# A change to a kernel

A Trainium2 kernel in raw Bass. Each change is traced through the code before it is run; then its result is given, and at the end why.

## The kernel

This version passes the check below. Parts that the changes do not touch are left out, as marked.

~~~python
from contextlib import ExitStack
import concourse.bass as bass
from concourse import mybir
ALU = mybir.AluOpType
ACT = mybir.ActivationFunctionType
AX = mybir.AxisListType
F32 = mybir.dt.float32
BF16 = mybir.dt.bfloat16
U8 = mybir.dt.uint8
MASKED = -1.0e30
LN_EPS = 1e-5
WINDOW = 64
QK_SCALE = 8.0
def has(k, count):
    return not isinstance(k, int) or 0 <= k < count
def need(eng, sem, value):
    if not isinstance(value, int) or value > 0:
        eng.wait_ge(sem, value)
def sweep(eng, body, first, last, steady, pairs):
    for k in range(first, steady):
        body(k, k % 2, k // 2)
    with eng.Fori(0, pairs) as p:
        for i in (steady, steady + 1):
            body(p * 2 + i, i % 2, p + i // 2)
    for k in range(steady + 2 * pairs, last + 1):
        body(k, k % 2, k // 2)
class Core:
    def __init__(self, nc, ctx, B, T, D, M):
        self.nc, self.sems = nc, []
        self.B, self.T, self.D, self.M = B, T, D, M
        self.x = self.sb(ctx, "x_all", [T, B, D])
        self.y = self.sb(ctx, "y_all", [T, B, D])
        self.hT = self.sb(ctx, "hT_all", [D, B, T])
        self.kT1 = self.sb(ctx, "kT1_all", [D, B, M])
        self.v1 = self.sb(ctx, "v1_all", [M, B, D])
        self.eye = self.sb(ctx, "eye", [128, 128])
        self.half = self.sb(ctx, "half", [128, 32])
        self.st = self.sb(ctx, "st_all", [T, B, 6])
        self.mv = self.sb(ctx, "mv_all", [T, B, 2])
        self.rs = self.sb(ctx, "rs_all", [T, B])
        self.bank = [ctx.enter_context(nc.psum_tensor(f"bank{i}", [128, 512], F32)) for i in range(8)]
    def sb(self, ctx, name, shape, dt=F32):
        return ctx.enter_context(self.nc.sbuf_tensor(name, shape, dt))
    def sem(self, name):
        self.sems.append(self.nc.alloc_semaphore(name=name))
        return self.sems[-1]
    def end_stage(self, ctx):
        self.nc.clear_and_free_semaphores(self.sems)
        self.sems = []
        self.nc.all_engine_barrier()
        ctx.close()
def on_rows(vector, rows):
    return bass.AP(vector.tensor, vector.offset, [[0, rows], *vector.ap])
def cross_attention_0(core, dram):
    nc, B, T, D, M = core.nc, core.B, core.T, core.D, core.M
    DK = 64
    H = dram["WqT0"].shape[1] // DK
    C = H // 2
    G = 4
    NG = H // G
    E = DK + 1
    SCALE = float(DK) ** 0.5
    x, y, hT, eye = core.x, core.y, core.hT, core.eye
    pj, ps, pt, pv = core.bank[0:2], core.bank[2:4], core.bank[4:6], core.bank[6:8]
    ctx = ExitStack()
    def sb(name, shape, dt=F32):
        return core.sb(ctx, "a_" + name, shape, dt)
    def sem(name):
        return core.sem("a_" + name)
    wq = sb("wq", [D, C, 128])
    wk = sb("wk", [D, C, 128])
    wv = sb("wv", [D, H * DK])
    wo = sb("wo", [128, C, D])
    bo = sb("bo", [T, D])
    wk1 = sb("wk1", [D, D])
    wv1 = sb("wv1", [D, D])
    bk1 = sb("bk1", [D, 1])
    bv1 = sb("bv1", [M, D])
    ctxT = sb("ctxT", [D, 2, M])
# ... lines 80 to 86 stand in the diff
    o = sb("o", [T, 2, H, DK])
    oT = sb("oT", [128, C, T])
    top = sb("top", [T, NG, G])
    rec = sb("rec", [T, 2, G])
    st = sb("st", [T, B, 6])
    mv = sb("mv", [T, B, 2])
    rs = sb("rs", [T, B])
    st1 = sb("st1", [T, 6])
    mv1 = sb("mv1", [T, 2])
    ve1 = sb("ve1", [T, 1])
    rs1 = sb("rs1", [T, 1])
    seen = sb("seen", [T, 2])
    x_loaded = sem("x_loaded")
    w_loaded = sem("w_loaded")
    unit_loaded = [sem("unit_loaded0"), sem("unit_loaded1")]
    filled = sem("filled")
    stats = sem("stats")
    varied = sem("varied")
    rooted = sem("rooted")
    normed = sem("normed")
    h_turned = sem("h_turned")
    hT_out = sem("hT_out")
# ... lines 109 to 115 stand in the diff
    s_gated = sem("s_gated")
    s_masked = sem("s_masked")
    s_topped = sem("s_topped")
    s_shifted = sem("s_shifted")
# ... lines 120 to 130 stand in the diff
        return k + 1, g + 2 - NG, 1 - par, hk + par
    with nc.Block() as block:
        @block.sync
        def _(sp):
            sp.dma_start(x[:, :, :], dram["x"].rearrange("b t d -> t b d")).then_inc(x_loaded, 16)
            sp.dma_start(eye[:, :], dram["eye"]).then_inc(x_loaded, 16)
            sp.dma_start(wk[:, :, :], dram["WkT0"].rearrange("d (c n) -> d c n", c=C)).then_inc(w_loaded, 16)
# ... lines 138 to 144 stand in the diff
            load(0, 0, 0)
            sp.dma_start(wv[:, :], dram["WvT0"]).then_inc(w_loaded, 16)
            sp.dma_start(wk1[:, :], dram["Wk1"]).then_inc(w_loaded, 16)
            sp.dma_start(wv1[:, :], dram["Wv1"]).then_inc(w_loaded, 16)
            sp.dma_start(bk1[:, :], dram["bk1"].rearrange("(d a) -> d a", a=1)).then_inc(w_loaded, 16)
            sp.dma_start(bv1[:, :], on_rows(dram["bv1"], M)).then_inc(w_loaded, 16)
            sp.dma_start(wo[:, :, :], dram["WoT0"].rearrange("(c n) d -> n c d", c=C)).then_inc(w_loaded, 16)
            sp.dma_start(bo[:, :], on_rows(dram["bo0"], T)).then_inc(w_loaded, 16)
            load(1, 1, 0)
            sweep(sp, load, 2, B - 1, 2, (B - 2) // 2)
# ... lines 155 to 163 stand in the diff
            pool.wait_ge(w_loaded, 16 * NW)
# ... lines 165 to 173 stand in the diff
            for i in range(B // 4):
# ... lines 175 to 198 stand in the diff
                                                 ACT.Copy).then_inc(v_out, 1)
                    if has(k, B):
# ... lines 201 to 210 stand in the diff
            dve.wait_ge(x_loaded, 32)
            for b in range(B):
                nc.vector.bn_stats(st[:, b, :], x[:, b, :]).then_inc(stats, 1)
            for b in range(B):
                dve.wait_ge(stats, b + 1)
                nc.vector.bn_aggr(mv[:, b, :], st[:, b, :]).then_inc(stats, 1)
            dve.wait_ge(stats, 2 * B)
            nc.vector.tensor_scalar(mv[:, :, 1], mv[:, :, 1], LN_EPS, None, ALU.add).then_inc(varied, 1)
            dve.wait_ge(rooted, 1)
            for b in range(B):
                nc.vector.tensor_scalar(y[:, b, :], x[:, b, :], mv[:, b, 0:1], rs[:, b:b + 1],
                                        ALU.subtract, ALU.mult).then_inc(normed, 1)
            dve.wait_ge(w_loaded, 16 * NW)
            dve.wait_ge(bo_added, 1)
# ... lines 225 to 246 stand in the diff
                        if g_ == 0:
                            need(dve, o_turned, b_ * 2 - 2)
                        src = pv[g_ % 2][:, 0:G * E].rearrange("t (h e) -> t h e", e=E)
                        nc.vector.reciprocal(rec[:, g_ % 2, :], src[:, :, DK]).then_inc(o_summed, 1)
                        dve.wait_ge(o_summed, b_ * NG + (g_ + 1))
# ... lines 252 to 284 stand in the diff
            for b in range(B):
                if b % 4 == 0:
                    need(pe, hT_out, b // 4 - 1)
                pe.wait_ge(normed, b + 1)
                t = nc.tensor.transpose(pj[b // 4 % 2][:, b % 4 * T:b % 4 * T + T], y[:, b, :], eye[:, :])
                if b % 4 == 3:
# ... lines 291 to 364 stand in the diff
    nc, B, T, D = core.nc, core.B, core.T, core.D
    hT, pj = core.hT, core.bank[0:2]
    turned, out = core.sem(name + "_turned"), core.sem(name + "_out")
    lo, hi = slice(0, D // 2), slice(D // 2, D)
    def on_tensor(pe):
        for b in range(B):
            if b % 4 == 0:
                need(pe, out, b // 4 - 1)
            if made is not None:
                pe.wait_ge(made, b + 1)
            t = nc.tensor.transpose(pj[b // 4 % 2][:, b % 4 * T:b % 4 * T + T], src[:, b, :], core.eye[:, :])
            if b % 4 == 3:
                t.then_inc(turned, 1)
    def on_scalar(act):
        for i in range(B // 4):
            act.wait_ge(turned, i + 1)
            bank = pj[i % 2][:, :].rearrange("d (b t) -> d b t", t=T)
            if shifted:
                nc.scalar.activation(hT[lo, 4 * i:4 * i + 4, :], bank[lo, :, :], ACT.Copy)
                nc.scalar.activation(hT[hi, 4 * i:4 * i + 4, 1:T], bank[hi, :, 0:T - 1], ACT.Copy).then_inc(out, 1)
            else:
                nc.scalar.activation(hT[:, 4 * i:4 * i + 4, :], bank, ACT.Copy).then_inc(out, 1)
    return on_tensor, on_scalar, out
def local_attention(core, dram, layer):
    nc, B, T, D = core.nc, core.B, core.T, core.D
    DH = 64
    F = dram["wqkv"].shape[2] // 3
    H = F // DH
    C = H // 2
    G, NG = 4, H // 4
    E = DH + 1
    y, hT, eye = core.y, core.hT, core.eye
    b_oT, b_v, b_o, b_q, b_k, b_p = (core.bank[i] for i in (0, 1, 2, 3, 4, 7))
    b_s = core.bank[5:7]
    ctx = ExitStack()
    def sb(name, shape, dt=F32):
        return core.sb(ctx, f"b{layer}_{name}", shape, dt)
    def sem(name):
        return core.sem(f"b{layer}_{name}")
    w = sb("w", [D, 3 * F])
    wo = sb("wo", [128, C, D])
    cos = sb("cos", [T, 2, DH])
    sin = sb("sin", [T, 2, DH])
    gain = sb("gain", [T, 2, DH])
    ta = sb("ta", [T, 2, DH])
    tb = sb("tb", [T, 2, DH])
    far = sb("far", [T, T])
    farb = sb("farb", [T, G, T], BF16)
    eyeb = sb("eyeb", [T, T], BF16)
    hs = sb("hs", [D, 2, T])
    raw = sb("raw", [T, 2, 2, H, DH])
    sq = sb("sq", [T, 2, H, DH])
    ss = sb("ss", [T, 2, 2, H])
    ri = sb("ri", [T, 2, 2, H])
    rot = sb("rot", [T, 2, 2, H, DH])
    tmp = sb("tmp", [T, 2, H, DH])
    v = sb("v", [T, 2, H, E])
    qT = sb("qT", [128, C, T])
    kz = sb("kz", [128, C, 2, T])
    p = sb("p", [T, NG, G, T])
    pT = sb("pT", [T, NG, G, T])
    top = sb("top", [T, NG, G])
    rec = sb("rec", [T, NG, G])
    o = sb("o", [T, 2, H, DH])
    oT = sb("oT", [128, C, T])
    loaded = sem("loaded")
    filled = sem("filled")
# ... lines 432 to 435 left out
    q_full, k_full, v_full = sem("q_full"), sem("k_full"), sem("v_full")
    qk_out, v_out = sem("qk_out"), sem("v_out")
# ... lines 438 to 441 left out
    s_full, s_topped, s_shifted, p_made = sem("s_full"), sem("s_topped"), sem("s_shifted"), sem("p_made")
    p_turned, pT_out = sem("p_turned"), sem("pT_out")
    o_full, o_summed, o_out = sem("o_full"), sem("o_summed"), sem("o_out")
    o_turned, oT_out = sem("o_turned"), sem("oT_out")
    out_full, y_made = sem("out_full"), sem("y_made")
    NL = 6
    STEPS = dict(first=-1, last=B + 1, steady=3, pairs=(B - 6) // 2)
    with nc.Block() as block:
        @block.sync
        def _(sp):
            sp.dma_start(w[:, :], dram["wqkv"][layer, :, :]).then_inc(loaded, 16)
            sp.dma_start(cos[:, :, :], dram["cos"]).then_inc(loaded, 16)
            sp.dma_start(sin[:, :, :], dram["sin"]).then_inc(loaded, 16)
            sp.dma_start(gain[:, :, :], on_rows(dram["qk_gain"][layer, :, :], T)).then_inc(loaded, 16)
            sp.dma_start(far[:, :], dram["far"]).then_inc(loaded, 16)
            sp.dma_start(wo[:, :, :], dram["wo"][layer, :, :].rearrange("(c n) d -> n c d", c=C)).then_inc(loaded, 16)
        @block.gpsimd
        def _(pool):
            nc.gpsimd.memset(hT[D // 2:D, :, 0:1], 0.0).then_inc(filled, 1)
            pool.wait_ge(filled, 1)
            nc.gpsimd.memset(v[:, :, :, DH:E], 1.0).then_inc(filled, 1)
            nc.gpsimd.memset(kz[:, :, :, :], 0.0).then_inc(filled, 1)
            pool.wait_ge(tables, 3)
            def body(k, par, hk):
# ... lines 466 to 468 left out
                for i in range(2):
                    pool.wait_ge(qk_out, n * 2 + (i + 1))
                    need(pool, both_made, k * 2 + (i + 1))
                    for r in range(2):
                        at, of = slice(32 * r, 32 * r + 32), slice(32 - 32 * r, 64 - 32 * r)
                        m = nc.gpsimd.tensor_tensor(tmp[:, i, :, at], raw[:, other, i, :, of],
                                                    tb[:, i, at].unsqueeze(1).to_broadcast([T, H, 32]), ALU.mult)
                    m.then_inc(sin_made, 1)
                    if i == 0:
                        pool.wait_ge(bounded, n + 1)
                        nc.gpsimd.tensor_tensor(ri[:, other, :, :], ss[:, other, :, :],
                                                core.half[:, 0:2 * H].rearrange("t (i h) -> t i h", i=2),
                                                ALU.pow).then_inc(rooted, 1)
                    pool.wait_ge(cos_made, n * 2 + (i + 1))
                    pool.wait_ge(sin_made, n * 2 + (i + 1))
                    nc.gpsimd.tensor_tensor(rot[:, other, i, :, :], rot[:, other, i, :, :], tmp[:, i, :, :],
                                            ALU.add).then_inc(both_made, 1)
                    pool.wait_ge(both_made, n * 2 + (i + 1))
                    pool.wait_ge(rooted, n + 1)
                    nc.gpsimd.tensor_tensor(rot[:, other, i, :, :], rot[:, other, i, :, :],
                                            ri[:, other, i, :].unsqueeze(2).to_broadcast([T, H, DH]),
                                            ALU.mult).then_inc(rot_made, 1)
            sweep(pool, body, **STEPS)
        @block.scalar
        def _(act):
            act.wait_ge(filled, 3)
            turn_act(act)
            def body(k, par, hk):
                n, other = k + 1, 1 - par
                if has(n, B):
                    for i, (bank, full) in enumerate(((b_q, q_full), (b_k, k_full))):
# ... lines 500 to 502 left out
                        nc.scalar.activation(raw[:, other, i, :, :].rearrange("t h d -> t (h d)"), bank[:, :],
                                             ACT.Copy).then_inc(qk_out, 1)
# ... lines 505 to 507 left out
                for g in range(NG):
                    if has(k - 1, B):
                        act.wait_ge(p_turned, (k - 1) * NG + (g + 1))
                        need(act, o_full, (k - 2) * NG + (g + 1) if not isinstance(k, int) or k >= 2 else 0)
                        nc.scalar.activation(pT[:, g, :, :].rearrange("t h q -> t (h q)"), b_p[:, :],
                                             ACT.Copy).then_inc(pT_out, 1)
                    if g == 0 and has(k, B):
                        act.wait_ge(k_turned, k + 1)
                        for r in range(2):
                            rows = slice(64 * r, 64 * r + 64)
                            nc.scalar.activation(kz[rows, :, r, :], b_k[rows, :].rearrange("a (c t) -> a c t", t=T),
                                                 ACT.Copy).then_inc(kz_out, 1)
                for g in range(NG):
                    if has(k, B):
                        act.wait_ge(s_shifted, k * NG + (g + 1))
                        nc.scalar.activation(p[:, g, :, :], p[:, g, :, :], ACT.Exp).then_inc(p_made, 1)
                if has(n, B):
                    act.wait_ge(v_full, n + 1)
                    need(act, o_full, k * NG)
                    nc.scalar.activation(v[:, other, :, 0:DH], b_v[:, :].rearrange("t (h d) -> t h d", d=DH),
                                         ACT.Copy).then_inc(v_out, 1)
            sweep(act, body, **STEPS)
        @block.vector
        def _(dve):
            dve.wait_ge(loaded, 16 * NL)
            nc.vector.tensor_tensor(ta[:, :, :], cos[:, :, :], gain[:, :, :], ALU.mult).then_inc(tables, 1)
            for r in range(2):
                at, of = slice(32 * r, 32 * r + 32), slice(32 - 32 * r, 64 - 32 * r)
                nc.vector.tensor_tensor(tb[:, :, at], sin[:, :, at], gain[:, :, of], ALU.mult).then_inc(tables, 1)
            for i in range(G):
                nc.vector.tensor_copy(farb[:, i, :], far[:, :]).then_inc(farb_made, 1)
            nc.vector.tensor_copy(eyeb[:, :], eye[:, :]).then_inc(farb_made, 1)
            dve.wait_ge(tables, 3)
            dve.wait_ge(hT_out, B // 4)
            def stage(n, place):
                need(dve, v_full, n - 1)
                nc.vector.tensor_scalar(hs[:, place, :], hT[:, n, :], 1.0, None, ALU.mult).then_inc(h_staged, 1)
            stage(0, 0)
            def body(k, par, hk):
                n, other = k + 1, 1 - par
                if has(k, B):
                    dve.wait_ge(q_turned, k + 1)
                    nc.vector.tensor_copy(qT[:, :, :].rearrange("a c t -> a (c t)"), b_q[:, :]).then_inc(qT_out, 1)
                if has(k - 2, B):
                    dve.wait_ge(o_turned, k - 1)
                    nc.vector.tensor_copy(oT[:, :, :].rearrange("a c t -> a (c t)"), b_oT[:, :]).then_inc(oT_out, 1)
                if has(n, B):
                    for i in range(2):
                        dve.wait_ge(qk_out, n * 2 + (i + 1))
                        need(dve, q_turned if i == 0 else k_turned, n - 2 if not isinstance(k, int) or k > 1 else 0)
                        nc.vector.tensor_tensor(rot[:, other, i, :, :], raw[:, other, i, :, :],
                                                ta[:, i, :].unsqueeze(1).to_broadcast([T, H, DH]),
                                                ALU.mult).then_inc(cos_made, 1)
                    dve.wait_ge(squared, n + 1)
                    need(dve, rooted, n - 1)
                    nc.vector.tensor_reduce(ss[:, other, :, :], sq[:, :, :, :], AX.X, ALU.add).then_inc(summed, 1)
                    dve.wait_ge(summed, n + 1)
                    nc.vector.tensor_scalar(ss[:, other, :, :], ss[:, other, :, :], 1e-24, None, ALU.max).then_inc(bounded, 1)
                for g in range(NG):
                    if has(k, B):
                        dve.wait_ge(s_full, k * NG + (g + 1))
                        s = b_s[g][:, :].rearrange("t (h m) -> t h m", m=T)
                        nc.vector.tensor_reduce(top[:, g, :], s, AX.X, ALU.max).then_inc(s_topped, 1)
                        dve.wait_ge(s_topped, k * NG + (g + 1))
                        need(dve, p_turned, (k - 1) * NG + (g + 1))
                        nc.vector.tensor_tensor(p[:, g, :, :], s, top[:, g, :].unsqueeze(2).to_broadcast([T, G, T]),
                                                ALU.subtract).then_inc(s_shifted, 1)
                    if has(k - 1, B):
                        dve.wait_ge(o_full, (k - 1) * NG + (g + 1))
                        if g == 0:
                            need(dve, o_turned, k - 2)
                        src = b_o[:, 0:G * E].rearrange("t (h e) -> t h e", e=E)
                        nc.vector.reciprocal(rec[:, g, :], src[:, :, DH]).then_inc(o_summed, 1)
                        dve.wait_ge(o_summed, (k - 1) * NG + (g + 1))
                        nc.vector.tensor_tensor(o[:, other, g * G:g * G + G, :], src[:, :, 0:DH],
                                                rec[:, g, :].unsqueeze(2).to_broadcast([T, G, DH]),
                                                ALU.mult).then_inc(o_out, 1)
                    if g == 0 and has(k - 2, B):
                        dve.wait_ge(out_full, k - 1)
                        nc.vector.tensor_tensor(y[:, k - 2, :], y[:, k - 2, :], b_oT[:, 0:D], ALU.add).then_inc(y_made, 1)
                if has(k + 2, B) and isinstance(k, int) or not isinstance(k, int):
                    stage(k + 2, par)
            sweep(dve, body, **STEPS)
        @block.tensor
        def _(pe):
# ... lines 593 to 595 left out
            pe.wait_ge(farb_made, G + 1)
            def body(k, par, hk):
# ... lines 598 to 613 left out
                def turn_p(g):
                    pe.wait_ge(p_made, (k - 1) * NG + (g + 1))
# ... lines 616 to 618 left out
                    m.then_inc(p_turned, 1)
                def scores(g):
# ... lines 621 to 630 left out
                    m.then_inc(s_full, 1)
                def apply_p(g):
                    pe.wait_ge(pT_out, (k - 1) * NG + (g + 1))
                    pe.wait_ge(v_out, k)
# ... lines 635 to 648 left out
                if has(k - 2, B):
                    pe.wait_ge(o_out, (k - 1) * NG)
# ... lines 651 to 654 left out
                    m.then_inc(o_turned, 1)
# ... lines 656 to 660 left out
                if has(k - 2, B):
                    pe.wait_ge(oT_out, k - 1)
                    for c in range(C):
                        m = nc.tensor.matmul(b_oT[:, 0:D], oT[:, c, :], wo[:, c, :], start=(c == 0), stop=(c == C - 1))
                    m.then_inc(out_full, 1)
# ... lines 666 to 671 left out
def local_ffn(core, dram, layer):
    nc, T, D = core.nc, core.T, core.D
    J = 2
    U = core.B // J
    N = J * T
# ... lines 677 to 680 left out
    y, eye = core.y, core.eye
    b_sh, b_hT, b_g, b_a, b_out = core.bank[0], core.bank[1], core.bank[2:4], core.bank[4:6], core.bank[6]
    ctx = ExitStack()
    def sb(name, shape, dt=F32):
        return core.sb(ctx, f"c{layer}_{name}", shape, dt)
    def sem(name):
        return core.sem(f"c{layer}_{name}")
# ... lines 688 to 694 left out
    hT = sb("hT", [D, 2, N])
# ... lines 696 to 700 left out
    seen = sb("seen", [T, 2])
# ... lines 702 to 706 left out
    out_full, out_added, y_made = sem("out_full"), sem("out_added"), sem("y_made")
    NL = 5 + 3 * CH
    STEPS = dict(first=-1, last=U, steady=2, pairs=(U - 4) // 2)
    def chunk(bank, c):
        return bank[c // 2][0:sizes[c], c % 2 * N:c % 2 * N + N]
    with nc.Block() as block:
        @block.sync
        def _(sp):
            count = [0]
            def load(out, src):
                sp.dma_start(out, src).then_inc(loaded, 16)
# ... lines 718 to 730 left out
        def _(pool):
            def body(k, par, hk):
                n = k + 1
                if has(n, U):
                    pool.wait_ge(varied, n + 1)
                    nc.gpsimd.tensor_tensor(rs[:, :], mv[:, :, 1], core.half[:, 0:J], ALU.pow).then_inc(rooted, 1)
            sweep(pool, body, **STEPS)
        @block.scalar
        def _(act):
            act.wait_ge(loaded, 16 * NL)
            def body(k, par, hk):
# ... lines 742 to 749 left out
                if has(n, U):
                    act.wait_ge(turned, n + 1)
                    nc.scalar.activation(hT[:, other, :], b_hT[:, 0:N], ACT.Identity, bias=lb[:, :],
                                         scale=lg[:, 0:1]).then_inc(hT_out, 1)
            sweep(act, body, **STEPS)
        @block.vector
        def _(dve):
            dve.wait_ge(loaded, 16 * NL)
            def body(k, par, hk):
                n, other = k + 1, 1 - par
                if has(n, U):
                    need(dve, turned, k if not isinstance(k, int) or k > 0 else 0)
                    nc.vector.tensor_scalar(s[:, other, :, 0:D // 2], y[:, bass.ds(n * J, J), 0:D // 2], 1.0, None,
                                            ALU.mult).then_inc(low_made, 1)
# ... lines 764 to 778 left out
                    nc.vector.tensor_scalar(mv[:, :, 1], mv[:, :, 1], LN_EPS, None, ALU.add).then_inc(varied, 1)
# ... lines 780 to 784 left out
                if has(k, U):
                    for c in range(CH):
# ... lines 787 to 791 left out
                        nc.vector.scalar_tensor_tensor(hh[0:sizes[c], c, :], chunk(b_a, c), b1a[0:sizes[c], c:c + 1],
                                                       gl[0:sizes[c], c, :], ALU.add, ALU.mult).then_inc(h_made, 1)
                if has(k - 1, U):
                    dve.wait_ge(out_full, k)
                    at = y[:, bass.ds((k - 1) * J, J), :]
                    nc.vector.tensor_tensor(at, at, b_out[:, 0:J * D].rearrange("t (j d) -> t j d", j=J),
                                            ALU.add).then_inc(out_added, 1)
# ... lines 799 to 802 left out
        def _(pe):
# ... lines 804 to 834 left out
def norm_stream(core, name, y_into_x=False):
    nc, B, D = core.nc, core.B, core.D
# ... lines 837 to 861 left out
def cross_attention_1(core, dram):
    nc, B, T, D, M = core.nc, core.B, core.T, core.D, core.M
    J = 2
    U = B // J
    SCALE = float(D) ** -0.5
    x, y, hT, eye = core.x, core.y, core.hT, core.eye
    b_q, b_s, b_pT, b_o, b_oT, b_out = core.bank[2:8]
    ctx = ExitStack()
    def sb(name, shape, dt=F32):
        return core.sb(ctx, "d_" + name, shape, dt)
    def sem(name):
        return core.sem("d_" + name)
    wq, wo = sb("wq", [D, D]), sb("wo", [D, D])
    bq, bo = sb("bq", [D, 1]), sb("bo", [T, D])
    qT = sb("qT", [D, 2, J, T])
    top = sb("top", [T, J])
# ... lines 878 to 883 left out
    oT = sb("oT", [D, J, T])
# ... lines 885 to 888 left out
    q_full, q_out = sem("q_full"), sem("q_out")
    s_full, s_topped, s_low, p_made = sem("s_full"), sem("s_topped"), sem("s_low"), sem("p_made")
    p_turned, pT_out = sem("p_turned"), sem("pT_out")
    o_full, o_summed, o_out = sem("o_full"), sem("o_summed"), sem("o_out")
    o_turned, oT_out = sem("o_turned"), sem("oT_out")
    out_full, x_made = sem("out_full"), sem("x_made")
    NL = 4
    STEPS = dict(first=-1, last=U + 1, steady=3, pairs=(U - 4) // 2)
    with nc.Block() as block:
        @block.sync
        def _(sp):
# ... lines 900 to 904 left out
        def _(pool):
# ... lines 906 to 911 left out
        def _(act):
# ... lines 913 to 934 left out
        def _(dve):
# ... lines 936 to 963 left out
        def _(pe):
# ... lines 965 to 1003 left out
def quantised_ffn(core, dram, out):
    nc, B, T, D = core.nc, core.B, core.T, core.D
    I = dram["w_gate"].shape[0]
# ... lines 1007 to 1009 left out
    N = B * T // NT
# ... lines 1011 to 1013 left out
    x, y, hT, eye = core.x, core.y, core.hT, core.eye
# ... lines 1015 to 1017 left out
    def sb(name, shape, dt=F32):
        return core.sb(ctx, "e_" + name, shape, dt)
    def sem(name):
        return core.sem("e_" + name)
# ... lines 1022 to 1045 left out
    loaded, filled, w_steps, w_turned, w_out = sem("loaded"), sem("filled"), sem("w_steps"), sem("w_turned"), sem("w_out")
# ... lines 1047 to 1053 left out
    out_full, out_scaled, out_made = sem("out_full"), sem("out_scaled"), sem("out_made")
# ... lines 1055 to 1058 left out
    def piece(i):
        t, c = divmod(i, CH)
        return c, slice(0, sizes[c]), slice(t * N, t * N + N)
    NP = CH * NT
    with nc.Block() as block:
        @block.sync
        def _(sp):
# ... lines 1066 to 1079 left out
        def _(pool):
# ... lines 1081 to 1097 left out
            for i in range(NP):
                c, rows, cols = piece(i)
# ... lines 1100 to 1102 left out
        def _(act):
# ... lines 1104 to 1110 left out
            for i in range(NP):
                c, rows, cols = piece(i)
# ... lines 1113 to 1116 left out
            for i in range(NP):
                c, rows, cols = piece(i)
# ... lines 1119 to 1121 left out
        def _(dve):
# ... lines 1123 to 1167 left out
            for i in range(NP):
                c, rows, cols = piece(i)
# ... lines 1170 to 1183 left out
            for i in range(NP):
                c, rows, cols = piece(i)
# ... lines 1186 to 1196 left out
        def _(pe):
# ... lines 1198 to 1212 left out
            for i in range(NP):
                c, rows, cols = piece(i)
# ... lines 1215 to 1229 left out
def program(nc, dram, out):
    B, T, D = dram["x"].shape
    M = dram["ctxT"].shape[2]
    with ExitStack() as ctx:
        core = Core(nc, ctx, B, T, D, M)
# ... lines 1235 to 1240 left out
def layout(inputs):
# ... lines 1242 to 1244 left out
    B, T, D = arr("x").shape
    M = arr("ctx_1024").shape[1]
    H = arr("fside_Bx16xSxS2_0").shape[1]
    DH = arr("L0_ffn_q_scale").shape[1]
# ... lines 1249 to 1295 left out
def kernel(**inputs):
# ... lines 1297 to 1301 left out
    dram = {k[3:]: nc.dram_tensor(k, a.shape, mybir.dt.from_np(a.dtype), kind="ExternalInput").ap()
# ... lines 1303 to 1307 left out
~~~

## The check

Each version is built for the chip and then run in the instruction-level simulator with its race detector on. The run must end, and the outputs must be finite and agree with the reference within bounds. A version can fail by a data race, a semaphore race, a deadlock, NaN or inf, wrong values, a read of memory that it has not written, or a refusal by the build. The simulator fills memory that was never written with NaN and refuses most reads of bytes that still belong to an earlier tile.

## Change 1, to the kernel above

~~~diff
--- before.py
+++ after.py
@@ -80,7 +80,7 @@
     gate = sb("gate", [T, 2, H, M])
     mask = sb("mask", [T, 2, H * M], U8)
     qT = sb("qT", [128, 2, C, T])
-    kz = sb("kz", [128, 2, C, 2, M])
+    kT = sb("kT", [128, 2, C, M])
     v = sb("v", [M, 2, H, E])
     p = sb("p", [T, NG, G, M])
     pT = sb("pT", [M, 2, G, T])
@@ -109,7 +109,6 @@
     bo_added = sem("bo_added")
     q_full, q_out = sem("q_full"), sem("q_out")
     k_full, k_out = sem("k_full"), sem("k_out")
-    k_half = sem("k_half")
     v_full, v_out = sem("v_full"), sem("v_out")
     kv1_full, kv1_out = sem("kv1_full"), sem("kv1_out")
     s_full = sem("s_full")
@@ -120,11 +119,13 @@
     p_made = sem("p_made")
     p_turned, pT_out = sem("p_turned"), sem("pT_out")
     o_full, o_summed, o_out = sem("o_full"), sem("o_summed"), sem("o_out")
-    o_turned, oT_out = sem("o_turned"), sem("oT_out")
+    o_turned, oT_out = sem("o_turned"), [sem("oT_lo_out"), sem("oT_hi_out")]
     out_full, x_made = sem("out_full"), sem("x_made")
     x_stats, x_mean, x_var, x_root, y_made = sem("x_stats"), sem("x_mean"), sem("x_var"), sem("x_root"), sem("y_made")
     NW = 9
-    STEPS = dict(first=-1, last=B, steady=2, pairs=(B - 4) // 2)
+    STEPS = dict(first=-1, last=B + 1, steady=2, pairs=(B - 4) // 2)
+    KT1 = slice(G * E, G * E + M)
+    ROW = slice(512 - D, 512)
     def ahead(k, par, hk, g):
         if g + 2 < NG:
             return k, g + 2, par, hk
@@ -138,7 +139,6 @@
             sp.dma_start(wq[:, :, :], dram["WqT0"].rearrange("d (c n) -> d c n", c=C)).then_inc(w_loaded, 16)
             def load(k, par, hk):
                 need(sp, s_masked, (k - 1) * NG)
-                need(sp, kv1_full, k - 1)
                 sp.dma_start(ctxT[:, par, :], dram["ctxT"][k, :, :]).then_inc(unit_loaded[par], 16)
                 sp.dma_start(gate[:, par, :, :], dram["gate"][k, :, :, :]).then_inc(unit_loaded[par], 16)
                 sp.dma_start(mask[:, par, :], dram["mask"][k, :, :]).then_inc(unit_loaded[par], 16)
@@ -155,9 +155,8 @@
         @block.gpsimd
         def _(pool):
             nc.gpsimd.memset(core.half[:, :], -0.5).then_inc(filled, 1)
-            nc.gpsimd.memset(kz[:, :, :, :, :], 0.0).then_inc(filled, 1)
             nc.gpsimd.memset(v[:, :, :, :], 1.0).then_inc(filled, 1)
-            pool.wait_ge(filled, 3)
+            pool.wait_ge(filled, 2)
             pool.wait_ge(varied, 1)
             nc.gpsimd.tensor_tensor(rs[:, :], mv[:, :, 1], core.half[:, 0:B], ALU.pow).then_inc(rooted, 1)
             pool.wait_ge(normed, B)
@@ -165,9 +164,16 @@
             nc.gpsimd.tensor_tensor(x[:, :, :], x[:, :, :], bo[:, :].unsqueeze(1).to_broadcast([T, B, D]),
                                     ALU.add).then_inc(bo_added, 1)
             def body(k, par, hk):
-                if has(k - 1, B):
-                    pool.wait_ge(x_var, k)
-                    nc.gpsimd.tensor_tensor(rs1[:, :], ve1[:, :], core.half[:, 0:1], ALU.pow).then_inc(x_root, 1)
+                for g in range(NG):
+                    b, gg, _, _ = ahead(k, par, hk, g)
+                    if has(b, B):
+                        pool.wait_ge(s_topped, b * NG + (gg + 1))
+                        nc.gpsimd.tensor_tensor(p[:, gg, :, :], p[:, gg, :, :],
+                                                top[:, gg, :].unsqueeze(2).to_broadcast([T, G, M]),
+                                                ALU.subtract).then_inc(s_shifted, 1)
+                    if g == 1 and has(k - 2, B):
+                        pool.wait_ge(x_var, k - 1)
+                        nc.gpsimd.tensor_tensor(rs1[:, :], ve1[:, :], core.half[:, 0:1], ALU.pow).then_inc(x_root, 1)
             sweep(pool, body, **STEPS)
         @block.scalar
         def _(act):
@@ -175,24 +181,29 @@
                 act.wait_ge(h_turned, i + 1)
                 nc.scalar.activation(hT[:, 4 * i:4 * i + 4, :].rearrange("d b t -> d (b t)"), pj[i % 2][:, :],
                                      ACT.Copy).then_inc(hT_out, 1)
-            act.wait_ge(filled, 3)
+            act.wait_ge(filled, 2)
             def body(k, par, hk):
                 n, other = k + 1, 1 - par
                 for g in range(NG):
-                    if g == 1 and has(n, B):
-                        for i in range(2):
+                    b, gg = (k, g + 1) if g + 1 < NG else (n, 0)
+                    if has(b, B):
+                        act.wait_ge(s_shifted, b * NG + (gg + 1))
+                        nc.scalar.activation(p[:, gg, :, :], p[:, gg, :, :], ACT.Exp, scale=SCALE).then_inc(p_made, 1)
+                    for i in range(2):
+                        four = slice(4 * i, 4 * i + 4)
+                        if g == 0 and has(n, B):
                             act.wait_ge(q_full, n * 2 + (i + 1))
-                            nc.scalar.activation(qT[:, other, 4 * i:4 * i + 4, :].rearrange("a c t -> a (c t)"),
-                                                 pj[i][:, :], ACT.Copy).then_inc(q_out, 1)
-                        for i in range(2):
+                            nc.scalar.activation(qT[:, other, four, :].rearrange("a c t -> a (c t)"), pj[i][:, :],
+                                                 ACT.Copy).then_inc(q_out, 1)
+                        if g == 1 and has(n, B):
                             act.wait_ge(k_full, n * 2 + (i + 1))
-                            for r in range(2):
-                                rows = slice(64 * r, 64 * r + 64)
-                                nc.scalar.activation(kz[rows, other, 4 * i:4 * i + 4, r, :],
-                                                     pj[i][rows, 0:4 * M].rearrange("a (c m) -> a c m", m=M),
-                                                     ACT.Copy).then_inc(k_out, 1)
-                    if g == 3 and has(n, B):
-                        for i in range(2):
+                            nc.scalar.activation(kT[:, other, four, :].rearrange("a c m -> a (c m)"),
+                                                 pj[i][:, 0:4 * M], ACT.Copy).then_inc(k_out, 1)
+                        if g == 2 and i == 0 and has(k - 1, B):
+                            act.wait_ge(o_turned, (k - 1) * 2 + 1)
+                            nc.scalar.activation(oT[:, four, :].rearrange("a c t -> a (c t)"), pj[i][:, :],
+                                                 ACT.Copy).then_inc(oT_out[0], 1)
+                        if g == 3 and has(n, B):
                             act.wait_ge(v_full, n * 2 + (i + 1))
                             nc.scalar.activation(v[:, other, 8 * i:8 * i + 8, 0:DK],
                                                  pj[i][0:M, :].rearrange("m (h d) -> m h d", d=DK),
@@ -201,10 +212,6 @@
                         act.wait_ge(p_turned, k * NG + (g + 1))
                         nc.scalar.activation(pT[:, g % 2, :, :].rearrange("m g t -> m (g t)"), pt[g % 2][0:M, :],
                                              ACT.Copy).then_inc(pT_out, 1)
-                    b, gg, _, _ = ahead(k, par, hk, g)
-                    if has(b, B):
-                        act.wait_ge(s_shifted, b * NG + (gg + 1))
-                        nc.scalar.activation(p[:, gg, :, :], p[:, gg, :, :], ACT.Exp, scale=SCALE).then_inc(p_made, 1)
             sweep(act, body, **STEPS)
         @block.vector
         def _(dve):
@@ -225,22 +232,6 @@
             def body(k, par, hk):
                 n, other = k + 1, 1 - par
                 for g in range(NG):
-                    b, gg, bp, hb = ahead(k, par, hk, g)
-                    if has(b, B):
-                        dve.wait_ge(unit_loaded[bp], hb * 48 + 48)
-                        need(dve, p_turned, b * NG + (gg + 1 - NG))
-                        dve.wait_ge(s_full, b * NG + (gg + 1))
-                        nc.vector.tensor_tensor(p[:, gg, :, :], ps[gg % 2][:, 0:G * M].rearrange("t (h m) -> t h m", m=M),
-                                                gate[:, bp, gg * G:gg * G + G, :], ALU.mult).then_inc(s_gated, 1)
-                        dve.wait_ge(s_gated, b * NG + (gg + 1))
-                        flat = p[:, gg, :, :].rearrange("t h m -> t (h m)")
-                        nc.vector.scalar_tensor_tensor(flat, mask[:, bp, gg * G * M:(gg + 1) * G * M], MASKED, flat,
-                                                       ALU.mult, ALU.add).then_inc(s_masked, 1)
-                    if g == 3 and has(k - 1, B):
-                        for i in range(2):
-                            dve.wait_ge(o_turned, (k - 1) * 2 + (i + 1))
-                            nc.vector.tensor_copy(oT[:, 4 * i:4 * i + 4, :].rearrange("a c t -> a (c t)"),
-                                                  pj[i][:, :]).then_inc(oT_out, 1)
                     b_, g_, op = (k, g - 2, par) if g >= 2 else (k - 1, g + 2, other)
                     if has(b_, B):
                         dve.wait_ge(o_full, b_ * NG + (g_ + 1))
@@ -252,33 +243,47 @@
                         nc.vector.tensor_tensor(o[:, op, g_ * G:g_ * G + G, :], src[:, :, 0:DK],
                                                 rec[:, g_ % 2, :].unsqueeze(2).to_broadcast([T, G, DK]),
                                                 ALU.mult).then_inc(o_out, 1)
+                    if g == 3 and has(n, B):
+                        dve.wait_ge(kv1_full, n + 1)
+                        nc.vector.tensor_scalar(core.kT1[:, n, :], pv[1][:, KT1], bk1[:, 0:1], None, ALU.add)
+                        nc.vector.tensor_tensor(core.v1[:, n, :], pv[1][0:M, ROW], bv1[:, :],
+                                                ALU.add).then_inc(kv1_out, 1)
+                    if g == 0 and has(k - 2, B):
+                        dve.wait_ge(out_full, k - 1)
+                        nc.vector.tensor_tensor(x[:, k - 2, :], x[:, k - 2, :], pv[0][:, ROW], ALU.add).then_inc(x_made, 1)
+                    if g == 1 and has(k - 2, B):
+                        dve.wait_ge(x_stats, k - 1)
+                        nc.vector.tensor_copy(seen[:, 1:2], st1[:, 0:1])
+                        nc.vector.bn_aggr(mv1[:, :], st1[:, :]).then_inc(x_mean, 1)
+                    b, gg, bp, hb = ahead(k, par, hk, g)
+                    if has(b, B):
+                        dve.wait_ge(unit_loaded[bp], hb * 48 + 48)
+                        need(dve, p_turned, b * NG + (gg + 1 - NG))
+                        dve.wait_ge(s_full, b * NG + (gg + 1))
+                        nc.vector.tensor_tensor(p[:, gg, :, :], ps[gg % 2][:, 0:G * M].rearrange("t (h m) -> t h m", m=M),
+                                                gate[:, bp, gg * G:gg * G + G, :], ALU.mult).then_inc(s_gated, 1)
+                    if g == 0 and has(k - 2, B):
+                        dve.wait_ge(x_made, k - 1)
+                        nc.vector.tensor_copy(seen[:, 0:1], eye[:, 0:1])
+                        nc.vector.bn_stats(st1[:, :], x[:, k - 2, :]).then_inc(x_stats, 1)
+                    if g == 1 and has(k - 2, B):
+                        dve.wait_ge(x_mean, k - 1)
+                        nc.vector.tensor_scalar(ve1[:, :], mv1[:, 1:2], LN_EPS, None, ALU.add).then_inc(x_var, 1)
+                    if has(b, B):
+                        dve.wait_ge(s_gated, b * NG + (gg + 1))
+                        flat = p[:, gg, :, :].rearrange("t h m -> t (h m)")
+                        nc.vector.scalar_tensor_tensor(flat, mask[:, bp, gg * G * M:(gg + 1) * G * M], MASKED, flat,
+                                                       ALU.mult, ALU.add).then_inc(s_masked, 1)
+                    if g == 2 and has(k - 2, B):
+                        dve.wait_ge(x_root, k - 1)
+                        nc.vector.tensor_scalar(y[:, k - 2, :], x[:, k - 2, :], mv1[:, 0:1], rs1[:, 0:1],
+                                                ALU.subtract, ALU.mult).then_inc(y_made, 1)
+                    if g == 2 and has(k - 1, B):
+                        dve.wait_ge(o_turned, k * 2)
+                        nc.vector.tensor_copy(oT[:, 4:8, :].rearrange("a c t -> a (c t)"), pj[1][:, :]).then_inc(oT_out[1], 1)
                     if has(b, B):
                         dve.wait_ge(s_masked, b * NG + (gg + 1))
                         nc.vector.tensor_reduce(top[:, gg, :], p[:, gg, :, :], AX.X, ALU.max).then_inc(s_topped, 1)
-                        dve.wait_ge(s_topped, b * NG + (gg + 1))
-                        nc.vector.tensor_tensor(p[:, gg, :, :], p[:, gg, :, :],
-                                                top[:, gg, :].unsqueeze(2).to_broadcast([T, G, M]),
-                                                ALU.subtract).then_inc(s_shifted, 1)
-                    if g == 3 and has(n, B):
-                        dve.wait_ge(kv1_full, n + 1)
-                        nc.vector.tensor_scalar(core.kT1[:, n, :], pj[0][:, 0:M], bk1[:, 0:1], None, ALU.add)
-                        nc.vector.tensor_tensor(core.v1[:, n, :], pj[0][0:M, 128:128 + D], bv1[:, :],
-                                                ALU.add).then_inc(kv1_out, 1)
-                    if g == 3 and has(k - 1, B):
-                        b = k - 1
-                        dve.wait_ge(out_full, b + 1)
-                        nc.vector.tensor_tensor(x[:, b, :], x[:, b, :], pj[1][:, 0:D], ALU.add).then_inc(x_made, 1)
-                        dve.wait_ge(x_made, b + 1)
-                        nc.vector.tensor_copy(seen[:, 0:1], eye[:, 0:1])
-                        nc.vector.bn_stats(st1[:, :], x[:, b, :]).then_inc(x_stats, 1)
-                        dve.wait_ge(x_stats, b + 1)
-                        nc.vector.tensor_copy(seen[:, 1:2], st1[:, 0:1])
-                        nc.vector.bn_aggr(mv1[:, :], st1[:, :]).then_inc(x_mean, 1)
-                        dve.wait_ge(x_mean, b + 1)
-                        nc.vector.tensor_scalar(ve1[:, :], mv1[:, 1:2], LN_EPS, None, ALU.add).then_inc(x_var, 1)
-                        dve.wait_ge(x_root, b + 1)
-                        nc.vector.tensor_scalar(y[:, b, :], x[:, b, :], mv1[:, 0:1], rs1[:, 0:1],
-                                                ALU.subtract, ALU.mult).then_inc(y_made, 1)
             sweep(dve, body, **STEPS)
         @block.tensor
         def _(pe):
@@ -291,74 +296,88 @@
                     t.then_inc(h_turned, 1)
             pe.wait_ge(hT_out, B // 4)
             pe.wait_ge(w_loaded, 16 * NW)
+            def piece(k, par, hk, g, i):
+                n, other = k + 1, 1 - par
+                if g == 0 and has(n, B):
+                    need(pe, v_out, k * 2 + (i + 1))
+                    for c in range(4):
+                        m = nc.tensor.matmul(pj[i][:, c * T:c * T + T], wq[:, 4 * i + c, :], hT[:, n, :])
+                    m.then_inc(q_full, 1)
+                if g == 1 and has(n, B):
+                    if i == 0:
+                        pe.wait_ge(unit_loaded[other], (hk + par) * 48 + 48)
+                    pe.wait_ge(q_out, n * 2 + (i + 1))
+                    for c in range(4):
+                        m = nc.tensor.matmul(pj[i][:, c * M:c * M + M], wk[:, 4 * i + c, :], ctxT[:, other, :])
+                    m.then_inc(k_full, 1)
+                if g == 2 and has(k - 1, B):
+                    if has(n, B):
+                        pe.wait_ge(k_out, n * 2 + (i + 1))
+                    else:
+                        pe.wait_ge(v_out, B * 2)
+                        need(pe, oT_out[i], k - 1)
+                    if i == 0:
+                        pe.wait_ge(o_out, k * NG)
+                    for c in range(4 * i, 4 * i + 4):
+                        m = nc.tensor.transpose(pj[i][:, c % 4 * T:c % 4 * T + T],
+                                                o[:, other, 2 * c:2 * c + 2, :].rearrange("t h d -> t (h d)"), eye[:, :])
+                    m.then_inc(o_turned, 1)
+                if g == 3 and has(n, B):
+                    if has(k - 1, B):
+                        pe.wait_ge(oT_out[i], k)
+                    else:
+                        pe.wait_ge(k_out, n * 2 + (i + 1))
+                    m = nc.tensor.matmul(pj[i][0:M, :], ctxT[:, other, :], wv[:, i * 512:i * 512 + 512])
+                    m.then_inc(v_full, 1)
             def body(k, par, hk):
                 n, other = k + 1, 1 - par
                 for g in range(NG):
-                    if g == 1 and has(n, B):
-                        pe.wait_ge(unit_loaded[other], (hk + par) * 48 + 48)
-                        for i in range(2):
-                            need(pe, *((kv1_out, n) if i == 0 else (x_made, n - 2)))
-                            for c in range(4):
-                                m = nc.tensor.matmul(pj[i][:, c * T:c * T + T], wq[:, 4 * i + c, :], hT[:, n, :])
-                            m.then_inc(q_full, 1)
-                        for i in range(2):
-                            pe.wait_ge(q_out, n * 2 + (i + 1))
-                            for c in range(4):
-                                m = nc.tensor.matmul(pj[i][:, c * M:c * M + M], wk[:, 4 * i + c, :], ctxT[:, other, :])
-                            m.then_inc(k_full, 1)
+                    piece(k, par, hk, g, 0)
                     b, gg, bp, _ = ahead(k, par, hk, g)
                     if has(b, B):
                         need(pe, s_gated, b * NG + (gg - 1))
                         if g == 2:
-                            pe.wait_ge(k_out, b * 4 + 4)
+                            pe.wait_ge(q_out, b * 2 + 2)
+                            pe.wait_ge(k_out, b * 2 + 2)
                         for i in range(G):
                             h = gg * G + i
-                            m = nc.tensor.matmul(ps[gg % 2][:, i * M:i * M + M], qT[:, bp, h // 2, :],
-                                                 kz[:, bp, h // 2, h % 2, :])
+                            rows = slice(h % 2 * DK, h % 2 * DK + DK)
+                            m = nc.tensor.matmul(ps[gg % 2][:, i * M:i * M + M], qT[rows, bp, h // 2, :],
+                                                 kT[rows, bp, h // 2, :])
                         m.then_inc(s_full, 1)
-                    if g == 3 and has(n, B):
-                        for i in range(2):
-                            if has(k - 1, B):
-                                pe.wait_ge(oT_out, (k - 1) * 2 + (i + 1))
-                            m = nc.tensor.matmul(pj[i][0:M, :], ctxT[:, other, :], wv[:, i * 512:i * 512 + 512])
-                            m.then_inc(v_full, 1)
+                    piece(k, par, hk, g, 1)
                     if has(k, B):
                         pe.wait_ge(p_made, k * NG + (g + 1))
                         need(pe, pT_out, k * NG + (g - 1))
                         for i in range(G):
                             m = nc.tensor.transpose(pt[g % 2][0:M, i * T:i * T + T], p[:, g, i, :], eye[:, :])
                         m.then_inc(p_turned, 1)
-                    if g == 3 and has(n, B):
-                        pe.wait_ge(v_out, n * 2 + 2)
-                        nc.tensor.matmul(pj[0][:, 0:M], wk1[:, :], ctxT[:, other, :])
-                        m = nc.tensor.matmul(pj[0][0:M, 128:128 + D], ctxT[:, other, :], wv1[:, :])
+                    b_, g_, bp_ = (k, g - 1, par) if g else (k - 1, NG - 1, other)
+                    need(pe, o_out, b_ * NG + (g_ - 1))
+                    if g == 2 and has(n, B):
+                        need(pe, kv1_out, n)
+                        nc.tensor.matmul(pv[1][:, KT1], wk1[:, :], ctxT[:, other, :])
+                        m = nc.tensor.matmul(pv[1][0:M, ROW], ctxT[:, other, :], wv1[:, :])
                         m.then_inc(kv1_full, 1)
-                    b_, g_, bp_ = (k, g - 1, par) if g else (k - 1, NG - 1, other)
+                    if g == 3 and has(k - 1, B):
+                        pe.wait_ge(oT_out[0], k)
+                        pe.wait_ge(oT_out[1], k)
+                        need(pe, x_made, k - 1)
+                        for c in range(C):
+                            m = nc.tensor.matmul(pv[0][:, ROW], oT[:, c, :], wo[:, c, :], start=(c == 0), stop=(c == C - 1))
+                        m.then_inc(out_full, 1)
                     if has(b_, B):
                         pe.wait_ge(pT_out, b_ * NG + (g_ + 1))
-                        pe.wait_ge(v_out, b_ * 2 + 2)
-                        need(pe, o_out, b_ * NG + (g_ - 1))
+                        if g == 1:
+                            pe.wait_ge(v_out, b_ * 2 + 2)
+                        if g == 0 and has(k, B):
+                            pe.wait_ge(kv1_out, k + 1)
+                        if g_ % 2 == 0:
+                            need(pe, x_made, k - 1 if g_ == 0 else k - 2)
                         for i in range(G):
                             m = nc.tensor.matmul(pv[g_ % 2][:, i * E:i * E + E], pT[:, g_ % 2, i, :],
                                                  v[:, bp_, g_ * G + i, :])
                         m.then_inc(o_full, 1)
-                    if g == 2 and has(k - 1, B):
-                        if has(n, B):
-                            pe.wait_ge(k_out, n * 4 + 4)
-                        else:
-                            pe.wait_ge(kv1_out, B)
-                            pe.wait_ge(x_made, k - 1)
-                        pe.wait_ge(o_out, k * NG)
-                        for c in range(C):
-                            m = nc.tensor.transpose(pj[c // 4][:, c % 4 * T:c % 4 * T + T],
-                                                    o[:, other, 2 * c:2 * c + 2, :].rearrange("t h d -> t (h d)"), eye[:, :])
-                            if c % 4 == 3:
-                                m.then_inc(o_turned, 1)
-                    if g == 3 and has(k - 1, B):
-                        pe.wait_ge(oT_out, k * 2)
-                        for c in range(C):
-                            m = nc.tensor.matmul(pj[1][:, 0:D], oT[:, c, :], wo[:, c, :], start=(c == 0), stop=(c == C - 1))
-                        m.then_inc(out_full, 1)
             sweep(pe, body, **STEPS)
     core.end_stage(ctx)
 def turn_stream(core, name, src, shifted, made=None):
~~~

### Trace

1. Hunks in order.
- `kz` becomes `kT [128, 2, C, M]`.
- Semaphore `k_half` goes. `oT_out` becomes a pair.
- `STEPS` now has `last=B + 1`. Column slices `KT1` and `ROW` are new.
- The load drops its `kv1_full` wait.
- Pool drops the `kz` memset, so `filled` reaches 2. Pool gains the subtraction into `p` (`s_shifted`), and the power moves to g == 1 of k-2.
- ACT: exp moves to the head of each g; q, k, oT-low and v copies are spread over g = 0..3, on `pj[0:2]`.
- DVE: normalising goes first; kv1 is read from `pv[1]`, the output row from `pv[0]`; stats are spread over g = 0..2 of k-2; oT-high is copied from `pj[1]`.
- PE: `piece` issues the q, k, o-turn and v work; scores use 64-row slices of `qT` and `kT`; kv1 and out go to `pv`; the `o_out` need stands ahead of them.

2. Sizes. `wv` is cut in two pieces of 512, so H = 16, C = 8, G = NG = 4, E = 65. `pj` turned four at a time over 512 columns gives T = 128. `KT1` is 260 to 260+M and `ROW` is the last D columns, 384 to 512 if D = 128. They are disjoint for M up to 124. M's value is not printed, so this point stays open. `kT` takes half of `kz`, so space shrinks.

3. Trips. `sweep` runs k = -1, 0, 1 as integers, then pairs from 2 to B-3, then `range(steady + 2 * pairs, last + 1)`, which is B-2, B-1, B, B+1. The two last trips are integers, and there `has(k, B)` is False.

4. `ctxT` reuse with the removed load wait: load(k) overwrites slot par after `s_masked >= (k-1)*4`, so after (k-2, 3) is masked. Unit k-2's `ctxT` readers on PE are k, v and kv1, issued in trip k-3, g = 1..3. Does (k-2, 3) imply them? Scores (k-2, 3) are issued in trip k-2, g == 1, later than all three on PE. MATMULs complete in program order, as the Trainium skill's TensorE page says, so `s_full` behind that mask covers them. The order holds through the chain.

5. `p` chain: DVE gate writes, mask, `s_topped`; Pool waits `s_topped >= b*4 + gg + 1`, subtracts and raises `s_shifted`; ACT waits it and raises `p_made`; PE transposes; the next gate waits `p_turned >= b*4 + gg + 1 - 4`. `top[:, gg]` is rewritten only after that same chain. Pool touches SBUF only. All ordered.

6. `pj` banks. Trip k: q of n waits `v_out >= 2k + i + 1`; k waits `q_out`; the o-turn waits `k_out >= 2n + i + 1`; v waits `oT_out[i] >= k`. Each is the last reader of `pj[i]`. In trip B-1, n = B, so the else branch waits `v_out >= 2B` and `oT_out[i] >= B-2`; both are reached. At k = B: `v_out >= 2B` and `oT_out[i] >= B-1`, both reached. Closed by those waits.

7. Middle trip for a cycle of waits. DVE g = 0 needs `o_full` of (k-1, 2), from PE trip k-1. Its `out_full >= k-1` is from PE trip k-1, g = 3. DVE g = 1 needs (k-1, 3), PE g = 0. Pool's power at g = 1 follows `x_var` of DVE g = 1; DVE takes `x_root` at g = 2. PE g = 2 turns o after `o_out >= 4k`, which is DVE g = 1. PE g = 3 needs both `oT_out` at k, from ACT and DVE g = 2. No cycle appears in the steady trips.

8. `pv` sharing. Kv1 at g = 2 follows `need(pe, o_out, 4k + 0)`, so (k-1, 3) has left `pv[1]`. DVE reads kv1 at g = 3 before it reads any later group; PE's (k, 3) into `pv[1]` at the next g = 0 waits `kv1_out`. But (k, 1) into `pv[1]` is issued right behind kv1 on PE. DVE waits `o_full` of (k, 1) first, then `kv1_full`, so both writes have ended. Out at g = 3 follows `o_out >= 4k + 1`, so (k, 0) has left `pv[0]`; DVE reads `ROW` at the next g = 0 after `out_full`, and (k+1, 0) waits `x_made`. But what of (k, 2), issued behind out? DVE normalises (k, 2) before it waits for `out_full`, and PE's work on `pv[0]` is finished with that group. Ordered.

9. That same `need` at the end of the sweep: is its value always reached? The lines are `b_, g_, bp_ = (k, g - 1, par) if g else (k - 1, NG - 1, other)` and `need(pe, o_out, b_ * NG + (g_ - 1))`. They stand directly under `for g in range(NG)`, outside `if has(b_, B)`. In the old code the same need stood inside that `if`.
- `o_out` is raised once per group, by the DVE multiply under `if has(b_, B)`: 4B in total.
- k = B, g = 0: b_ = B-1, g_ = 3: 4B-2, reached.
- k = B, g = 1: b_ = B, g_ = 0: 4B-1, reached.
- k = B, g = 2: g_ = 1: 4B, reached once DVE's trip B, g = 1 is done.
- k = B, g = 3: g_ = 2: 4B+1. No instruction raises it to that.

`need` tests only `not isinstance(value, int) or value > 0`, so the wait is emitted. PE stops there for good.

10. Who else is caught: the matmuls into `pv[0][:, ROW]` for unit B-1 stand after that wait, so `out_full` stays at B-1. DVE in trip B+1, g = 0, waits `out_full >= k-1 = B`, and stops. Pool waits `x_var >= B` in trip B+1. PE, DVE and Pool never reach the stage's end. No schedule avoids it.

11. Scores by row slices: `rows = slice(h % 2 * DK, ...)` gives heads 0 and 1 the partitions 0-63 and 64-127, both writing `ps[gg % 2]`, one bank, back to back with no wait between. The Trainium skill's PSUM page says that different row tiles may not access one bank at the same time and that such writes raise a collision. The zero padding of `kz` kept the full 128 rows. This is a hazard on the chip from trip -1 onward. Whether the simulator's detector models two writes of one in-order engine as a conflict is not shown.

12. Weighing. The wait for `o_out >= 4B + 1` is certain on every schedule, since only 4B increments exist. The row-tile collision comes earlier in time but depends on concurrency inside TensorE being checked. The remaining ordering closed, apart from M's unprinted size. The forecast is a hang, with the bank conflict as second choice.

Verdict before the run: it deadlocks (chance of passing: 3 in 100).

### Result

The version failed with a data race.

~~~text
PsumBankConflict: PSUM bank conflict (core 0): PE WRITE(bank2) and the earlier PE WRITE(bank2) both use PSUM bank 2, partitions 0-31, and nothing orders them: the earlier instruction is PE instruction #33 and engine PE is only synchronized with PE instructions through #32. PSUM collision: two Tensor Engine matmuls from different row tiles (stationary operands at SBUF partitions 0 and 64, tiling mode 64x128) write the same PSUM bank quadrant (partitions 0-127 and 0-127) without ordering. The PE array runs different row tiles of one tiling mode concurrently; on trn2 this is NRT error 1004 (PSUM_COLLISION) at 4 or more fp32 columns per matmul and silently wrong sums at 1-2 columns.
Prior Instruction I-1117 :  PE Matmult wait:S[a_k_out]>=2 out=[dt.float32@bank2_set:[[512, 128], [1, 77]]] in=[dt.float32@a_kT_set:[[1232, 64], [1, 77]], dt.float32@a_qT_set:[[2048, 64], [1, 128]]] start_tensor_calc=True stop_tensor_calc=True tile_size=(64, 128) tile_position=(0, 0) 
Current Instruction I-1118 :  PE Matmult out=[dt.float32@bank2_set+77:[[512, 128], [1, 77]]] in=[dt.float32@a_kT_set+78848:[[1232, 64], [1, 77]], dt.float32@a_qT_set+131072:[[2048, 64], [1, 128]]] start_tensor_calc=True stop_tensor_calc=True tile_size=(64, 128) tile_position=(64, 0) 
~~~

## Trying a fix

Step 11: I-1117 (head 0, rows 0-63) and I-1118 (head 1, rows 64-127) both write bank2, 77 columns each. PE must wait for its own even heads before the odd ones. Step 9's unreachable 4B+1, still latent, is mended by guarding that need with `has(b_, B)`.

~~~diff
--- before.py
+++ after.py
@@ -113,4 +113,5 @@
     kv1_full, kv1_out = sem("kv1_full"), sem("kv1_out")
     s_full = sem("s_full")
+    s_half = sem("s_half")
     s_gated = sem("s_gated")
     s_masked = sem("s_masked")
@@ -340,9 +341,12 @@
                             pe.wait_ge(q_out, b * 2 + 2)
                             pe.wait_ge(k_out, b * 2 + 2)
-                        for i in range(G):
+                        for i in (0, 2, 1, 3):
                             h = gg * G + i
                             rows = slice(h % 2 * DK, h % 2 * DK + DK)
                             m = nc.tensor.matmul(ps[gg % 2][:, i * M:i * M + M], qT[rows, bp, h // 2, :],
                                                  kT[rows, bp, h // 2, :])
+                            if i == 2:
+                                m.then_inc(s_half, 1)
+                                pe.wait_ge(s_half, b * NG + (gg + 1))
                         m.then_inc(s_full, 1)
                     piece(k, par, hk, g, 1)
@@ -354,5 +358,6 @@
                         m.then_inc(p_turned, 1)
                     b_, g_, bp_ = (k, g - 1, par) if g else (k - 1, NG - 1, other)
-                    need(pe, o_out, b_ * NG + (g_ - 1))
+                    if has(b_, B):
+                        need(pe, o_out, b_ * NG + (g_ - 1))
                     if g == 2 and has(n, B):
                         need(pe, kv1_out, n)
~~~

Each group raises `s_half` once on head 2, so the wait for `b * NG + (gg + 1)` is reached and separates the row tiles; reuse of a bank still follows `s_gated`. The new guard drops no needed order: in trip B the o-turn already waits for 4B. M is 77, so `KT1` ends at 337, below `ROW` at 384. One extra semaphore is small; a hidden fault in left-out lines is the remaining risk. Chance of passing: 85 in 100.

The patched version passed the check.

The pass confirms that a PE wait on `s_half` between the even and odd heads of a group orders the row tiles; the patched version was not run on a chip. The patch cures the fault and keeps the half-sized `kT` and its 64-row operands. It gives up issuing a group's four matmuls without a break. The `has(b_, B)` guard answers step 9's count, but no run tested it alone.

## Why change 1 failed

The deciding rule is in the message and on the Trainium skill's PSUM page: different row tiles must not write one bank at the same time, and software must order them. TensorE's queue order does not. Before the change, `kz` padding gave every score matmul 128 rows, hence a single row tile. The fault is real on a chip too: the page measured error 1004 at 4 or more fp32 columns.

The trace in hindsight. Step 11 had the pair and the rule, then left the case open because the detector's model was "not shown". Step 12 ranked it second since it "depends on concurrency". But a race check asks for an order, not for an overlap in time. The check names a race detector and counts a data race as a failure. The first scores come in trip -1 and the hang in trip B, so the conflict is met first whatever follows.

Step 9's arithmetic holds: at k = B, g = 3 the wait asks for 4B + 1, and only 4B increments exist. That hang was never run, since the first run stopped earlier and the patched version guards the wait. Step 2's open size closes with M = 77: `KT1` ends at 337, below 384 for D = 128.

To carry over. When matmuls are cut to operands of fewer rows than the array, check that two of them in different row tiles of one tiling mode do not write one quadrant of a PSUM bank with only queue order between them. Where nothing orders such a pair, rank a conflict in an early trip above a hang in a late one.
